# A change to a kernel

A Trainium2 kernel in raw Bass. Each change is traced through the code before it is run; then its result is given, and at the end why.

## The inputs

From the reference program:

~~~python
kernel_name = 'mk_gps_d1_gnn_r8_33d41a'
~~~

The reference program's inputs, by name, type and shape:

~~~text
x: float32 [6250, 256]
src: int32 [100000]
dst: int32 [100000]
L0_gnn_W: float32 [256, 256]
L0_mix_wq: float32 [256, 256]
L0_mix_bq: float32 [256]
L0_mix_wk: float32 [256, 256]
L0_mix_bk: float32 [256]
L0_mix_wv: float32 [256, 256]
L0_mix_bv: float32 [256]
L0_mix_wo: float32 [256, 256]
L0_mix_bo: float32 [256]
L0_ffn_Wr: float32 [256, 8]
L0_ffn_br: float32 [8]
L0_ffn_ln_g: float32 [8, 256]
L0_ffn_ln_b: float32 [8, 256]
L0_ffn_W1: float32 [8, 256, 1024]
L0_ffn_b1: float32 [8, 1024]
L0_ffn_W2: float32 [8, 1024, 256]
L0_ffn_b2: float32 [8, 256]
~~~

## The kernel

This version passes the check below. Parts that the changes do not touch are left out, as marked.

~~~python
import concourse.bass as bass
from concourse import mybir
from contextlib import ExitStack
F32, BF16, I32, I16 = mybir.dt.float32, mybir.dt.bfloat16, mybir.dt.int32, mybir.dt.int16
ALU = mybir.AluOpType
ACT = mybir.ActivationFunctionType
AX = mybir.AxisListType
P = 128
N_NODES = 6250
D = 256
KD = D // P
NT = -(-N_NODES // P)
LAST = N_NODES - (NT - 1) * P
# ... lines 14 to 44 left out
CPAD = CG * P
E = 8
TOPK = 2
H = 1024
# ... lines 49 to 55 stand in the diff
PC = 14
assert EC % NT == 0 and SORTN % (8 * GSTEPS) == 0 and NT % 4 == 1 and ST % 2 == 1
CT_DVE = 14
HG = 4
# ... lines 60 to 63 left out
assert PICKS % PC == 0 and PC % 2 == 0 and (PICKS // PC) % 2 == 1 and ST % 4 == 1
# ... lines 65 to 67 left out
        self.eng, self.sem, self.count = eng, sem, 0
    def add(self, ins):
        self.count += 1
        return ins.then_inc(self.sem, 1)
    def sync(self):
        self.eng.wait_ge(self.sem, self.count)
    def link(self, ins):
        self.add(ins)
        self.sync()
def when(eng, tick, sem, value):
    if not isinstance(value, int):
        eng.wait_ge(sem, value)
        eng.sem_inc(tick, 1)
    elif value > 0:
        eng.wait_ge(sem, value)
def tiles(eng, body, slots=2):
    for t in range(slots):
        body(t, t)
    with eng.Fori(1, NT // slots) as i:
# ... lines 87 to 90 left out
def gps_layer(nc, x, src, dst, src_rest, dst_rest, gnn_w, wq, bq, wkv, bkv, wo, bo,
              wr, br, ln_gT, ln_bT, w1, b1, w2, b2, out):
    ctx = ExitStack()
    with ctx:
        def sb(name, words, dt=F32):
            return ctx.enter_context(nc.sbuf_tensor(name, [P, words], dt))
        def sem(name):
            return ctx.enter_context(nc.semaphore(name))
        def dram(name, shape, dt):
            return nc.dram_tensor(name, shape, dt, kind="Internal").ap()
        table = dram("table", [NT * P, D], F32)
# ... lines 102 to 108 stand in the diff
        ACC = sb("ACC", (NT + 1) * D)
        CONST = sb("CONST", 4 * P)
        SMALL = sb("SMALL", 27 * 50)
        BIG = sb("BIG", 5650)
        S1, S2 = KD * NT * P, NT * D
        def piece(area, at, n, dt=F32):
            words = n if dt in (F32, I32) else (n + 1) // 2
            ap = area[:, at:at + words]
            return ap if dt == F32 else ap.bitcast(dt)
        def grid(area, at, a, b, dt=F32):
            return piece(area, at, a * b, dt).rearrange("p (a b) -> p a b", b=b)
        ident, iota, tri, ones = (CONST[:, k * P:(k + 1) * P] for k in range(4))
        acc = grid(ACC, 0, NT + 1, D)
        def small(k, n=NT, dt=F32):
            return piece(SMALL, 50 * k, n, dt)
        rstd, nmr, mask, dinv, junk = (small(k) for k in range(5))
        gate0, gate1 = small(5), small(6)
        bqc, pcol = small(9, KD), piece(SMALL, 452, 1)
        g_s, b_s = grid(SMALL, 454, KD, E), grid(SMALL, 470, KD, E)
        col = [small(k, 50) for k in range(10, 24)]
        sdeg, dinv2, var2 = small(7), small(8), small(0)
        stat_in, stat_root = grid(SMALL, 1000, 2, 50), grid(SMALL, 1100, 2, 50)
        unscale, rstd2, nmr2 = small(1), small(25), small(26)
        q_all = grid(W1A, 0, KD, NT * P)
        xr = grid(W2A, 0, NT, D)
        oh_lo = [grid(W1A, S1 + s * 1416, P, HB, BF16) for s in range(2)]
        oh_hi = [grid(W1A, S1 + s * 1416 + HB * P // 2, NT, HB, BF16) for s in range(2)]
        digits = grid(W2A, S2 + 1400, P, HB, BF16)
        bias3 = W1A[0:3, S1 + 2832:S1 + 2832 + 3 * D // 2].bitcast(BF16)
        ones_b = W1A[0:3, S1 + 3216:S1 + 3216 + P // 2].bitcast(BF16)
        bias_in3 = ACC[0:3, 0:3 * D]
        bias_rest = ACC[0:3, 3 * D:6 * D]
        bias_parts = [ACC[0:3, 6 * D + k * 3 * D // 2:6 * D + (k + 1) * 3 * D // 2].bitcast(BF16) for k in range(3)]
        bias_pick = [ACC[0:3, 12 * D + k:12 * D + k + 1] for k in range(3)]
        wkv_s, gw_s, wq_s = grid(BIG, 0, KD, 2 * D), grid(BIG, 1024, KD, D), grid(BIG, 1536, KD, D)
        xn = [piece(BIG, 2048 + 256 * s, D) for s in range(2)]
        xnT = [grid(BIG, 2560 + 256 * s, KD, P) for s in range(2)]
        ka, kb, kc = (piece(BIG, 3072 + 256 * k, D) for k in range(3))
        vbuf = grid(BIG, 3840, KD, P + 1)
        srcI, dstI, packed = (piece(W2A, S2 + k * EC, EC, I32) for k in range(3))
        group_of, lo_of, hi_of = (piece(W2A, S2 + 3 * EC + k * EC // 2, EC, BF16) for k in range(3))
        group_cmp = grid(W2A, S2 + 1000, CG, NGR - 1)
        row_no, row_place, *row_step = (piece(W2A, S2 + 1400 + NROWS * k, NROWS) for k in range(4))
# ... lines 152 to 154 left out
        stats_x = grid(BIG, 3072, NT, 6)
        zeros = W2A[:, S2 + 3528:S2 + 3528 + D]
        work = piece(BIG, 4098, SORTN)
        workI = piece(BIG, 4098, SORTN, I32)
        sorted_g, sorted_i = piece(BIG, 4962, GV), piece(BIG, 4962, GV, I32)
        stage_raw = [piece(BIG, 5034 + GV * s, GV, I32) for s in range(2)]
        row_at = [piece(BIG, 5178 + GR * s, GR, I32) for s in range(2)]
        row_all = piece(BIG, 5214, NROWS, I32)
        NF = SORTN - EC
        fill, fill_flat, fillI = grid(BIG, 5430, NGR, ROW - 1), piece(BIG, 5430, NF), piece(BIG, 5510, NF, I32)
        chunk_g = BIG[0:CG, 5440:5440 + P]
        chunk_w = BIG[0:CG, 5568:5568 + P // UNROLL]
        chunk_wI = BIG[0:CG, 5600:5600 + P // UNROLL].bitcast(I32)
        head_mask, wo_s = piece(W1A, S1, P), grid(W1A, S1 + P, KD, D)
        NH = P // DEPTH
        kv_ext = grid(W1A, S1 + 640, KD, P + NH)
        ksum = piece(W1A, S1 + 1152, KD)
        q_neg, q_exp, q_relu = (piece(W1A, S1 + 1200 + 256 * k, D) for k in range(3))
        mixed, mixedT = piece(W1A, S1 + 1968, D), grid(W1A, S1 + 2224, KD, P)
        q_den = piece(W1A, S1 + 2480, KD * NH)
        raw, src_u, dst_u, same = (piece(BIG, 1024 * k, CPAD, I32) for k in range(4))
        raw3 = grid(BIG, 0, CG, P, I32)
        lo_f, dst_f, same_f = piece(BIG, 1024, CPAD), piece(BIG, 2048, CPAD), piece(BIG, 3072, CPAD)
        G = [grid(BIG, UNROLL * D * s, UNROLL, D) for s in range(BATCHES)]
        dst_T, lo_neg = piece(W2A, S2, CHUNKS, I32), piece(W2A, S2 + CHUNKS, CHUNKS)
        OH = [grid(area, at, UNROLL, GN) for area, at in ((BIG, 4098), (W2A, S2 + 2 * CHUNKS))]
        group_row = W2A[0:1, S2 + 2976:S2 + 2976 + CPAD // UNROLL].bitcast(I32)
        iota2 = piece(W2A, S2 + 3232, GN)
        idx_s = [piece(W2A, S2 + 3784 + UNROLL * s, UNROLL, I32) for s in range(BATCHES)]
        NE = NT * E
        R0 = KD * H * 4 + E * D
        logits, pick0, pick1, both, tmp, rank, totals, runs = (grid(W1A, R0 + NE * k, NT, E) for k in range(8))
        xs2 = [grid(BIG, 512 * s, 2, D) for s in range(4)]
        x2T = [grid(BIG, 2048 + 512 * s, 2 * KD, P) for s in range(4)]
        wr_s, br_s = grid(BIG, 5448, KD, E), piece(BIG, 5464, E)
        stats2 = grid(BIG, 5150, NT, 6)
        expert_m8 = grid(BIG, 4192, NT, E)
        exp_tot, exp_tiles, exp_base, slot_e, exp_i = (piece(BIG, 4592 + 16 * k, E) for k in range(5))
        expI = piece(BIG, 4680, E, I32)
        pc_digits = grid(BIG, 0, P, PC, BF16)
        pc_at = [grid(BIG, 896 * (1 + s), P, PC, BF16) for s in range(2)]
        pc_tile = [grid(BIG, 2688 + 736 * s, ST, PC, BF16) for s in range(2)]
# ... lines 197 to 207 stand in the diff
        b2_all = piece(W1A, KD * H * 4, E * D)
# ... lines 209 to 217 stand in the diff
        consts_ready = sem("consts_ready")
        pads_set = sem("pads_set")
        edges_in, x_in_s, weights_in = sem("edges_in"), sem("x_in"), sem("weights_in")
        cleared_edges = sem("cleared_edges")
# ... lines 222 to 245 left out
        x2T_ps, x2T_ready, logit_ps = sem("x2T_ps"), sem("x2T_ready"), sem("logit_ps")
        res_ready, pc_rows = sem("res_ready"), sem("pc_rows")
        pick_ready, gap_ready, gap_exp, ranks_ps, places_ready = (
            sem("pick_ready"), sem("gap_ready"), sem("gap_exp"), sem("ranks_ps"), sem("places_ready"))
# ... lines 250 to 261 stand in the diff
            sp.dma_start(srcI[:, 0:FULL], src).then_inc(edges_in, 16)
            sp.dma_start(dstI[:, 0:FULL], dst).then_inc(edges_in, 16)
            sp.wait_ge(pads_set, 1)
            with nc.allow_non_contiguous_dma(reason="one edge per partition"):
# ... lines 266 to 270 left out
            sp.dma_start(xr[0:LAST, NT - 1, :], x[(NT - 1) * P:N_NODES, :]).then_inc(x_in_s, 16)
            sp.dma_start(wkv_s, wkv.rearrange("(k p) n -> p k n", p=P)).then_inc(weights_in, 16)
            sp.dma_start(gw_s, gnn_w.rearrange("(k p) n -> p k n", p=P)).then_inc(weights_in, 16)
            sp.dma_start(wq_s, wq.rearrange("(k p) n -> p k n", p=P)).then_inc(weights_in, 16)
            sp.dma_start(bqc, bq).then_inc(weights_in, 16)
            sp.wait_ge(consts_ready, 1)
# ... lines 277 to 282 stand in the diff
                sp.wait_ge(table_ready, k + 1)
                ts_ = slice(k * TPART, (k + 1) * TPART)
                sp.dma_start(table.rearrange("(t p) d -> p t d", p=P)[:, ts_, :], acc[:, ts_, :]).then_inc(table_out, 16)
            sp.dma_start(wo_s, wo.rearrange("(k p) n -> p k n", p=P)).then_inc(wo_in, 16)
# ... lines 287 to 298 left out
            sp.dma_start(b2_all, b2.rearrange("e (o n) -> o (e n)", o=1).to_broadcast([P, E * D])).then_inc(b2_in, 16)
            sp.wait_ge(cleared_edges, 16)
            sp.wait_ge(added, BATCHES * STEPS * UNROLL)
            for j in range(NPAIR):
                n = min(2, NT - 2 * j)
                sp.wait_ge(xs_ready, 2 * j + n)
                sp.dma_start(token_x[2 * j * P:(2 * j + n) * P, :].rearrange("(t p) d -> p t d", p=P), xs2[j % 4][:, 0:n, :]
                             ).then_inc(xs_out[j % 4], 16)
            sp.dma_start(W2A[:, :].rearrange("p (e c n) -> p e c n", e=E, c=KH),
# ... lines 308 to 314 left out
            def expert_of(t):
                return nc.sync.value_load(expert_row[0:1, bass.ds(t, 1)], min_val=0, max_val=E - 1)
            def load_w1(t, s):
                e = expert_of(t)
                when(sp, tk_s, hid_ps, t - 3)
# ... lines 320 to 346 stand in the diff
            ch.add(pool.memset(zeros, 0.0))
            ch.sync()
            pool.sem_inc(consts_ready, 1)
            ch.add(pool.memset(ident, 0.0))
# ... lines 351 to 354 left out
            ch.add(pool.iota(pcol, pattern=[[0, 1]], base=0, channel_multiplier=1, allow_small_or_imprecise_dtypes=True))
            ch.add(pool.iota(junk, pattern=[[0, NT]], base=SLOTS, channel_multiplier=1, allow_small_or_imprecise_dtypes=True))
            ch.sync()
            ch.add(pool.affine_select(out=ident, in_=ident, compare_op=ALU.not_equal, fill=1.0, base=0,
# ... lines 359 to 361 left out
            ch.add(pool.affine_select(out=mask[:, NT - 1:NT], in_=mask[:, NT - 1:NT], compare_op=ALU.is_ge, fill=0.0,
                                      base=LAST - 1, pattern=[[0, 1]], channel_multiplier=-1))
            ch.sync()
            pool.sem_inc(consts_ready, 1)
            ch.add(pool.memset(ones_b, 1.0))
            for k in range(3):
                ch.add(pool.tensor_scalar(bias_pick[k], pcol[0:3, :], float(k), None, ALU.is_equal, ALU.bypass))
# ... lines 369 to 379 left out
            pool.sem_inc(bias3_ready, 1)
# ... lines 381 to 383 left out
            for g in range(1, NBK):
                ch.link(pool.tensor_scalar(row_step[g % 2], row_no, col[4][:, g:g + 1], col[3][:, g:g + 1], ALU.is_ge, ALU.mult))
                ch.link(pool.tensor_tensor(row_place, row_place, row_step[g % 2], ALU.add))
            ch.link(pool.tensor_copy(row_all, row_place))
            pool.sem_inc(rows_ready, 1)
            pool.wait_ge(cleared_edges, 16)
            def scatter_group(g, s):
                when(pool, tk_g, stage_ready, g + 1)
                for j in range(GR):
                    pool.indirect_dma_start(edge_rows, bass.IndirectOffsetOnAxis(ap=row_at[s][:, j:j + 1], axis=0),
                                            stage_raw[s][:, ROW * j:ROW * (j + 1)], None).then_inc(scat[s], 16)
            with pool.Fori(0, NG // 2) as i:
# ... lines 396 to 398 left out
            def gather_batch(n, h):
                when(pool, tk_g, idx_ready, n + 1)
                for u in range(UNROLL):
                    if u % 2 == 0:
                        when(pool, tk_g, seg, (n - BATCHES) * UNROLL + u + 2)
                    pool.indirect_dma_start(G[h][:, u, :], None, table,
                                            bass.IndirectOffsetOnAxis(ap=idx_s[h][:, u:u + 1], axis=0)).then_inc(gath[h][u // 2], 16)
            for h in range(BATCHES):
                gather_batch(h, h)
            with pool.Fori(1, STEPS) as i:
                for h in range(BATCHES):
# ... lines 410 to 432 stand in the diff
            def tt(o, a, b, op):
                return dve.tensor_tensor(o, a, b, op)
            def ts(o, a, s1, op0, s2=None, op1=ALU.bypass):
                return dve.tensor_scalar(o, a, s1, s2, op0, op1)
# ... lines 437 to 442 left out
            dve.sem_inc(pads_set, 1)
# ... lines 444 to 453 left out
            dve.sem_inc(group_of_ready, 1)
            ch.link(tt(packed, srcI, dstI, ALU.is_equal))
# ... lines 456 to 458 left out
            ch.link(dve.scalar_tensor_tensor(out=lo_of, in0=packed, scalar=float(2 * P), in1=dstI, op0=ALU.mult, op1=ALU.add))
            cnt, need, nrow, off_step, rs, nch, cb, off, t0 = col[0:9]
            nI = small(19, 50, I32)
            with dve.Fori(0, CT_DVE // 7) as i:
                for u in range(7):
                    t = i * 7 + u
                    dve.tensor_scalar(eq_scratch[u % 2], group_of, iota[:, bass.ds(t, 1)], None, ALU.is_equal, ALU.add,
                                      accum_out=cnt[:, bass.ds(t, 1)])
                    if u != 0:
                        dve.drain()
# ... lines 469 to 471 left out
            ch.link(ts(nI[:, 0:NGR], cnt[:, 0:NGR], float(ROW - 1), ALU.add))
            ch.link(ts(nI[:, 0:NGR], nI[:, 0:NGR], ROW.bit_length() - 1, ALU.logical_shift_right))
            ch.link(dve.tensor_copy(nrow[:, 0:NGR], nI[:, 0:NGR]))
            ch.add(dve.scalar_tensor_tensor(out=need[:, 0:NGR], in0=nrow[:, 0:NGR], scalar=float(ROW), in1=cnt[:, 0:NGR],
                                            op0=ALU.mult, op1=ALU.subtract))
            ch.link(dve.reduce_sum(t0[:, 0:1], nrow[:, 0:NGR], axis=AX.X))
            ch.link(ts(nrow[:, NGR:NBK], t0[:, 0:1], -1.0, ALU.mult, float(NROWS), ALU.add))
            dve.sem_inc(counts_ready, 1)
            for j in range(ROW - 1):
                ch.add(ts(fill[:, :, j], need[:, 0:NGR], float(j), ALU.is_gt))
            ch.add(ts(t0[:, 0:NGR], iota[:, 0:NGR], -1.0, ALU.mult, float(NGR), ALU.add))
# ... lines 483 to 485 left out
            ch.add(ts(fill_flat[:, 0:nf], fill_flat[:, 0:nf], -1.0, ALU.mult, float(NGR), ALU.add))
            ch.add(dve.memset(fill_flat[:, nf:NF], float(NGR)))
            ch.sync()
            ch.link(ts(fillI, fill_flat, float(GN * ((1 << CODE) + 1)), ALU.mult))
            ch.add(ts(workI[:, EC:SORTN], fillI, MASK, ALU.bitwise_xor, FLAG, ALU.bitwise_or))
            dve.wait_ge(prefix_ready, 1)
            nb = slice(0, NBK)
            ch.link(ts(nI[:, nb], B[6][:, 64:64 + NBK], float(RPC - 1), ALU.add))
# ... lines 494 to 499 left out
            ch.link(dve.scalar_tensor_tensor(out=off[:, nb], in0=cb[:, nb], scalar=float(RPC), in1=rs[:, nb],
# ... lines 501 to 503 left out
            dve.sem_inc(offsets_ready, 1)
# ... lines 505 to 517 left out
            def onehots(t, s):
# ... lines 519 to 522 left out
                tt(oh_hi[s], digits[:, 0:NT, :], hi, ALU.is_equal).then_inc(oh_ready, 1)
            def sort_group(g, s, first, hist):
                for u in range(GSTEPS):
                    eight = sorted_g[:, 8 * u:8 * u + 8]
                    dve.max(eight, work)
                    dve.drain()
# ... lines 529 to 531 left out
                    dve.drain()
# ... lines 533 to 536 left out
                dve.tensor_copy(row_at[s], row_all[:, bass.ds(g * GR, GR)]).then_inc(stage_ready, 1)
                dve.drain()
            dve.wait_ge(x_in_s, 32)
            with dve.Fori(0, NT // 7) as i:
                for u in range(7):
                    t = i * 7 + u
                    dve.bn_stats(stats_x[:, bass.ds(t, 1), :], xr[:, bass.ds(t, 1), :]).then_inc(bn_done, 1)
# ... lines 544 to 546 left out
            dve.sem_inc(std_in, 1)
# ... lines 548 to 550 left out
            dve.sem_inc(norm_ready, 1)
# ... lines 552 to 559 left out
            dve.sem_inc(cgroup_ready, 1)
# ... lines 561 to 576 left out
            dve.sem_inc(cgroup_row, 1)
            ch.link(ts(col[9][:, 0:NT], B[5][:, 0:NT], 1.0, ALU.add))
            dve.sem_inc(std_in, 1)
# ... lines 580 to 599 left out
            dve.sem_inc(kvbd_ready, 1)
            def divide(t):
# ... lines 602 to 606 left out
                dve.drain()
                dve.reciprocal(q_den, q_den)
                dve.drain()
                tt(mixed.rearrange("p (g h d) -> p g h d", g=KD, h=NH), res[:, :, 0:P].rearrange("p g (h d) -> p g h d", h=NH),
                   den.unsqueeze(3).to_broadcast([P, KD, NH, DEPTH]), ALU.mult).then_inc(q_mixed, 1)
            def add_attention(t):
                dve.drain()
# ... lines 614 to 617 left out
            def add_inputs(t):
                dve.drain()
# ... lines 620 to 630 left out
            dve.sem_inc(unpacked, 1)
# ... lines 632 to 637 left out
            dve.sem_inc(unp_out, 1)
# ... lines 639 to 641 left out
            def add_sums(n):
                word = groups_of(n)
                for u in range(UNROLL):
# ... lines 645 to 647 left out
                    dve.drain()
# ... lines 649 to 673 left out
            dve.drain()
            dve.wait_ge(q_added, NT)
            def statistics(g):
                for t in g:
                    dve.bn_stats(stats2[:, t:t + 1, :], acc[:, t:t + 1, :])
                dve.drain()
            def variances(g):
                part = slice(g.start, g.stop)
                st6, n = stats2[:, part, :], len(g)
                sums, dm, var = small(18)[:, part], small(19)[:, part], var2[:, part]
# ... lines 684 to 686 left out
                dve.drain()
                dve.scalar_tensor_tensor(out=dm, in0=dm, scalar=0.25, in1=dm, op0=ALU.mult, op1=ALU.mult)
                dve.drain()
                dve.scalar_tensor_tensor(out=var, in0=var, scalar=1.0 / D, in1=dm, op0=ALU.mult, op1=ALU.add)
                dve.drain()
                tt(var, var, dinv2[:, part], ALU.mult)
                dve.drain()
                ts(stat_in[:, 1, part], var, LN_EPS, ALU.add)
                ts(stat_in[:, 0, part], var, 1.0 + LN_EPS, ALU.mult, LN_EPS * LN_EPS, ALU.add)
                dve.drain()
                dve.sem_inc(std_in, 1)
            def scales(k, g):
                part = slice(g.start, g.stop)
                dve.wait_ge(std_out, k + 3)
                dve.reciprocal(rstd2[:, part], stat_root[:, 0, part])
                dve.drain()
                tt(rstd2[:, part], rstd2[:, part], dinv[:, part], ALU.mult)
                dve.drain()
                dve.scalar_tensor_tensor(out=nmr2[:, part], in0=small(18)[:, part], scalar=-0.5, in1=rstd2[:, part],
                                         op0=ALU.mult, op1=ALU.mult)
                dve.drain()
                dve.sem_inc(norm2_ready, 1)
            statistics(LGROUPS[0])
            variances(LGROUPS[0])
            for k, g in enumerate(LGROUPS):
# ... lines 712 to 719 left out
            ch.link(ts(slot_e, iota[:, 0:E], -float(E), ALU.add))
# ... lines 721 to 727 left out
            for k, (top, pick) in enumerate(((best, pick0), (second, pick1))):
                ch.link(dve.tensor_reduce(top, logits, axis=AX.X, op=ALU.max))
                ch.link(tt(tmp, logits, top.unsqueeze(2).to_broadcast(full), ALU.is_equal))
                ch.link(tt(tmp, tmp, expert_m8, ALU.mult))
                ch.link(dve.tensor_reduce(which, tmp, axis=AX.X, op=ALU.min))
                ch.link(tt(pick, expert_m8, which.unsqueeze(2).to_broadcast(full), ALU.is_equal))
# ... lines 734 to 737 left out
            dve.sem_inc(pick_ready, 1)
            ch.link(tt(second, second, best, ALU.subtract))
            dve.sem_inc(gap_ready, 1)
# ... lines 741 to 752 left out
            ch.link(ts(expI, exp_tot, float(P - 1), ALU.add))
# ... lines 754 to 757 left out
            ch.link(ts(slot_e[:, 0:E - 1], exp_i[:, 0:E - 1], pcol, ALU.is_le))
            ch.link(dve.reduce_sum(exp_tot[:, 0:1], slot_e[:, 0:E - 1], axis=AX.X))
            ch.link(dve.tensor_copy(slot_eI, exp_tot[:, 0:1]))
            dve.sem_inc(slot_e_ready, 1)
            ch.link(ts(exp_base, exp_base, float(P), ALU.mult))
# ... lines 763 to 766 left out
            for c, pick in enumerate((pick0, pick1)):
                pf = col[13][:, 0:NT]
                ch.link(tt(tmp, rank, pick, ALU.mult))
                ch.link(dve.tensor_reduce(pf, tmp, axis=AX.X, op=ALU.add))
                ch.link(tt(pf, pf, mask, ALU.mult))
                ch.link(tt(pf, pf, junk, ALU.add))
                if c:
                    ch.link(dve.scalar_tensor_tensor(out=pf, in0=inv, scalar=float(P), in1=pf, op0=ALU.mult, op1=ALU.add))
                ch.link(dve.tensor_copy(slotI[:, c * NT:(c + 1) * NT], pf))
            for s in range(4):
# ... lines 777 to 783 stand in the diff
            ch.add(ts(digitI, slotI, P - 1, ALU.bitwise_and))
            ch.add(dve.tensor_copy(pc_digits, iota.unsqueeze(2).to_broadcast([P, P, PC])))
            ch.sync()
            ch.link(dve.tensor_copy(slot_at, digitI))
            ch.link(ts(digitI, slotI, 7, ALU.logical_shift_right))
            ch.link(dve.tensor_copy(slot_tile, digitI))
            def slot_digits(g, s):
                def cols(a, rows):
                    return a[:, bass.ds(g * PC, PC)].unsqueeze(1).to_broadcast([P, rows, PC])
                when(dve, tk_v, pc_used, g - 1)
                tt(pc_at[s], pc_digits, cols(slot_at, P), ALU.is_equal)
                tt(pc_tile[s], pc_digits[:, 0:ST, :], cols(slot_tile, ST), ALU.is_equal)
                dve.drain()
                dve.sem_inc(pc_ready, 1)
                tt(pc_tokens[s][:, 0:ST, :], pc_tile[s], cols(pick_col, ST), ALU.mult)
                dve.drain()
                dve.sem_inc(pc_ready, 1)
# ... lines 801 to 827 stand in the diff
                e = expert_of(t)
                when(dve, tk_v, xsT_ps, t + 1)
                when(dve, tk_v, hid_ps, t - 1)
                for k in range(KD):
                    last = ts(x_inT[s][:, k, :], B[6][:, s * D + k * P:s * D + (k + 1) * P], g_s[:, k, bass.ds(e, 1)], ALU.mult,
                              b_s[:, k, bass.ds(e, 1)], ALU.add)
                last.then_inc(xsT_ready, 1)
# ... lines 835 to 870 stand in the diff
            def cp(o, i, fn=ACT.Copy, **kw):
                return nc.scalar.activation(o, i, fn, **kw)
            act.wait_ge(group_of_ready, 1)
            for k in range(NGR - CT_DVE + 1):
                cp(sign_scratch[k % 2], group_of, ACT.Sign, bias=sign_bias[:, k:k + 1], accum_out=signs[:, k:k + 1])
                if k:
                    act.drain()
            act.sem_inc(signs_ready, 1)
# ... lines 879 to 882 left out
            def normalize(t, s):
                when(act, tk_a, t_ready, t - 1)
                xt = xr[:, bass.ds(t, 1), :].rearrange("p o d -> p (o d)")
                cp(xn[s], xt, ACT.Identity, scale=rstd[:, bass.ds(t, 1)], bias=nmr[:, bass.ds(t, 1)]).then_inc(xn_ready, 1)
            def transposed(t, s):
                when(act, tk_a, t_ready, t + 1)
                when(act, tk_a, hq_ready, t - 1)
                cp(xnT[s], B[0][:, s * D:(s + 1) * D].rearrange("p (g n) -> p g n", g=KD)).then_inc(xnT_ready, 1)
            def keys_values(t):
                when(act, tk_a, kv_ready, t + 1)
                when(act, tk_a, kv_done, t)
                cp(ka, B[1][:, 0:D], ACT.Relu, scale=-1.0)
                cp(kc, B[1][:, 0:D], ACT.Relu)
                act.drain()
                cp(kb, ka, ACT.Exp, scale=-1.0)
                m = mask[:, bass.ds(t, 1)]
# ... lines 899 to 901 left out
                act.drain()
                act.sem_inc(kvfm_ready, 1)
            def features_queries(t):
                when(act, tk_a, hq_ready, t + 1)
                cp(acc[:, bass.ds(t, 1), :].rearrange("p o d -> p (o d)"), B[2][:, 0:D])
                for g in range(KD):
                    last = cp(q_all[:, g, bass.ds(t * P, P)], B[2][:, D + g * P:D + (g + 1) * P], ACT.Identity,
# ... lines 909 to 919 left out
            with act.Fori(1, NT // 2) as i:
# ... lines 921 to 927 left out
            def query_terms(t, part):
                qt = q_all[:, :, bass.ds(t * P, P)]
                g3 = lambda a: a.rearrange("p (g n) -> p g n", g=KD)
                if part == 0:
                    when(act, tk_a, q_ps, t)
                    cp(g3(q_neg), qt, ACT.Relu, scale=-1.0)
                elif part == 1:
                    cp(g3(q_relu), qt, ACT.Relu)
                else:
                    act.drain()
                    cp(q_exp, q_neg, ACT.Exp, scale=-1.0).then_inc(q_terms, 1)
            def transposed_mix(t):
                when(act, tk_a, q_mixedT_ps, t + 1)
                when(act, tk_a, q_out, t)
                cp(mixedT, B[4][:, 0:D].rearrange("p (g n) -> p g n", g=KD)).then_inc(q_mixedT, 1)
            def indices(n, h):
                for half in gath[h]:
                    when(act, tk_a, half, (n - h) * (32 // BATCHES))
                act.copy(idx_s[h], dst_T[:, bass.ds(n * UNROLL, UNROLL)]).then_inc(idx_ready, 1)
            def onehots(n, h):
                when(act, tk_a, seg, (n - 1) * UNROLL)
                for u in range(UNROLL):
                    cp(OH[h % 2][:, u, :], iota2, ACT.Abs, bias=lo_neg[:, bass.ds(n * UNROLL + u, 1)])
                act.drain()
# ... lines 952 to 963 left out
            with act.Fori(1, NT) as i:
                index_step(i)
            index_step(NT)
            with act.Fori(NT + 1, STEPS - 1) as i:
# ... lines 968 to 980 left out
            def roots(k):
                part = slice(LGROUPS[k].start, LGROUPS[k].stop)
                act.wait_ge(std_in, k + 3)
                cp(stat_root[:, :, part], stat_in[:, :, part], ACT.Sqrt).then_inc(std_out, 1)
            roots(0)
            for k, g in enumerate(LGROUPS):
                act.wait_ge(norm2_ready, k + 1)
                for t in g:
# ... lines 989 to 992 left out
                    cp(xs2[j % 4][:, t % 2, :], acc[:, t, :], ACT.Identity, scale=rstd2[:, t:t + 1], bias=nmr2[:, t:t + 1]
# ... lines 994 to 1001 left out
            cp(gate1, col[11][:, 0:NT], ACT.Exp).then_inc(gap_exp, 1)
            for g in range(PICKS // PC):
# ... lines 1004 to 1006 left out
                cp(pc_tokens[g % 2][:, ST:2 * ST, :], pc_tile[g % 2], scale=row_1).then_inc(pc_rows, 1)
            for t in range(NT):
                last = cp(acc[:, t, :], acc[:, t, :], scale=dinv[:, t:t + 1])
            last.then_inc(res_ready, 1)
            act.wait_ge(lnb_in, 48)
            act.wait_ge(slot_e_in, 16)
            def expert(t, s):
                e = nc.scalar.value_load(expert_row[0:1, bass.ds(t, 1)], min_val=0, max_val=E - 1)
                when(act, tk_a, hid_ps, t + 1)
                when(act, tk_a, y_ps, t - 1)
                for c in range(KH):
# ... lines 1018 to 1045 stand in the diff
            pe.wait_ge(consts_ready, 2)
            pe.wait_ge(counts_ready, 1)
            mm(B[6][:, 0:NBK], tri, col[2][:, 0:NBK], start=True, stop=True)
            mm(B[6][:, 64:64 + NBK], ones, col[2][:, 0:NBK], start=True, stop=True).then_inc(prefix_ready, 1)
            pe.wait_ge(bias3_ready, 1)
            pe.wait_ge(weights_in, 64)
            zb = zeros.bitcast(BF16)
            mm(B[3][:, 0:P + 1], zeros[:, 0:P], zeros[:, 0:P + 1], start=True, stop=False)
            mm(B[4][:, 0:P + 1], zeros[:, 0:P], zeros[:, 0:P + 1], start=True, stop=False)
            mm(B[5][:, 0:NT], zb[:, 0:P], zb[:, 0:NT], start=True, stop=False)
            def transpose_x(t, s):
                when(pe, tk_t, xn_ready, t + 1)
                when(pe, tk_t, xnT_ready, t - 1)
                for k in range(KD):
                    last = nc.tensor.transpose(B[0][:, s * D + k * P:s * D + (k + 1) * P], xn[s][:, k * P:(k + 1) * P], ident)
                last.then_inc(t_ready, 1)
            def keys_values(t, s):
                when(pe, tk_t, xnT_ready, t + 1)
                when(pe, tk_t, kvfm_ready, t)
# ... lines 1065 to 1068 left out
            def features_queries(t, s):
                when(pe, tk_t, proj_out, t)
# ... lines 1071 to 1077 left out
            def sum_kv(t):
                when(pe, tk_t, kvfm_ready, t + 1)
# ... lines 1080 to 1091 left out
            def histogram(t, s):
                when(pe, tk_t, oh_ready, t + 1)
# ... lines 1094 to 1099 left out
            with pe.Fori(HG // 2, NT // 2) as i:
# ... lines 1101 to 1105 left out
            mm(B[3][:, 0:P + 1], zeros[:, 0:P], zeros[:, 0:P + 1], start=False, stop=True)
            mm(B[4][:, 0:P + 1], zeros[:, 0:P], zeros[:, 0:P + 1], start=False, stop=True)
            mm(B[5][:, 0:NT], zb[:, 0:P], zb[:, 0:NT], start=False, stop=True).then_inc(sums_done, 1)
            pe.wait_ge(cgroup_ready, 1)
            nc.tensor.transpose(B[6][0:CG, 128:256], col[10][:, 0:CG], ident).then_inc(cgroup_T, 1)
            pe.wait_ge(unpacked, 1)
            for k in range(4):
                f = (dst_f, lo_f)[k // 2]
                for j in range(4):
                    c = (k % 2) * 4 + j
                    last = nc.tensor.transpose(B[k][:, j * P:(j + 1) * P], f[:, c * P:(c + 1) * P], ident)
# ... lines 1117 to 1127 left out
            def transpose_mix(t):
                when(pe, tk_t, q_mixed, t + 1)
                for g in range(KD):
                    last = nc.tensor.transpose(B[4][:, g * P:(g + 1) * P], mixed[:, g * P:(g + 1) * P], ident)
                last.then_inc(q_mixedT_ps, 1)
            def mix_out(t):
                when(pe, tk_t, q_mixedT, t + 1)
                when(pe, tk_t, q_added, t)
# ... lines 1136 to 1139 left out
            def sum_chunks(n, h):
                when(pe, tk_t, onehot_ready, n + 1)
                for u in range(UNROLL):
                    when(pe, tk_t, added, (n - 1) * UNROLL + u + 1)
                    if u % 2 == 0:
                        when(pe, tk_t, gath[h][u // 2], (n - h) * (32 // BATCHES) + 32)
# ... lines 1146 to 1162 left out
            with pe.Fori(1, NT) as i:
                sum_step(i)
            sum_step(NT)
            with pe.Fori(NT + 1, STEPS) as i:
# ... lines 1167 to 1169 left out
            def transpose_x2(j):
# ... lines 1171 to 1174 left out
                for k in range(n * KD):
                    last = nc.tensor.transpose(B[j % 4][:, k * P:(k + 1) * P], xs2[j % 4][:, k // KD, k % KD * P:(k % KD + 1) * P], ident)
# ... lines 1177 to 1194 left out
            mm(B[5][:, 0:2 * ST], zero_row[:, 0:P], zero_row[:, 0:2 * ST], start=True, stop=False)
            for g in range(PICKS // PC):
                pe.wait_ge(pc_ready, 2 * g + 2)
                pe.wait_ge(pc_rows, g + 1)
                for c in range(PC):
# ... lines 1200 to 1205 stand in the diff
                return nc.tensor.value_load(expert_row[0:1, bass.ds(t, 1)], min_val=0, max_val=E - 1)
            def inputs(t, s):
                when(pe, tk_t, xs_in[s], (t - s) * 4 + 16)
                when(pe, tk_t, xsT_ready, t - 1)
                for k in range(KD):
                    last = nc.tensor.transpose(B[6][:, s % 2 * D + k * P:s % 2 * D + (k + 1) * P],
                                               x_in[s][:, k * P:(k + 1) * P], ident)
                last.then_inc(xsT_ps, 1)
            def first_product(t, s4):
                s = s4 % 2
                when(pe, tk_t, xsT_ready, t + 1)
                when(pe, tk_t, w1_in[s4], (t - s4) * 4 + 16)
                when(pe, tk_t, hid_ready, t - 1)
                for c in range(KH):
                    for k in range(KD):
                        last = mm(B[2 * s + c // 4][:, c % 4 * P:(c % 4 + 1) * P], w1_buf[s4][:, k, c * P:(c + 1) * P],
                                  x_inT[s][:, k, :], start=k == 0, stop=k == KD - 1)
# ... lines 1223 to 1229 stand in the diff
                              start=k == 0, stop=k == KH - 1)
                last.then_inc(y_ps, 1)
            def step(t, s):
                if not isinstance(t, int) or t + 1 < ST:
                    first_product(t + 1, (s + 1) % 4)
# ... lines 1235 to 1240 stand in the diff
            step(0, 0)
            with pe.Fori(0, ST // 4 - 1) as i:
                for u in range(4):
                    step(i * 4 + 1 + u, (1 + u) % 4)
            for t in range(ST - 4, ST):
                step(t, t % 4)
def kernel(x, src, dst, L0_gnn_W, L0_mix_wq, L0_mix_bq, L0_mix_wk, L0_mix_bk, L0_mix_wv, L0_mix_bv, L0_mix_wo,
# ... lines 1248 to 1253 left out
    arrays = {
# ... lines 1255 to 1257 left out
        "wkv": np.concatenate([np.asarray(L0_mix_wk), np.asarray(L0_mix_wv)], axis=1),
# ... lines 1259 to 1266 left out
    out = nc.dram_tensor("out_dram", (N_NODES, D), F32, kind="ExternalOutput").ap()
# ... lines 1268 to 1270 left out
~~~

## The check

Each version is built for the chip and then run in the instruction-level simulator with its race detector on. The run must end, and the outputs must be finite and agree with the reference within bounds. A version can fail by a data race, a semaphore race, a deadlock, NaN or inf, wrong values, a read of memory that it has not written, or a refusal by the build. The simulator fills memory that was never written with NaN and refuses most reads of bytes that still belong to an earlier tile. The race detector takes semaphore waits and drains, with what follows from them, as order. Queue order serves between TensorE's matmuls and transposes, except in the row-tile case below; on another engine it does not order a compute instruction's write after an earlier compute instruction's read, whatever the distance. It also counts as data races, when nothing orders them, two engines on one PSUM bank and 32-partition quadrant, reads included; two matmuls from different row tiles of one tiling mode into one bank and quadrant; and two Pool instructions in which different Q7 cores both read or both write the same 16 partitions, the cores being counted from each operand's start partition. A wait on an engine's compute instruction covers its earlier compute instructions. Most reads of SBUF or PSUM bytes last written under another tensor's name are refused, padding included.

## Change 1, to the kernel above

~~~diff
--- before.py
+++ after.py
@@ -49,7 +49,6 @@
 KH = H // P
 ST = (N_NODES * TOPK - E) // P + E
 SLOTS = ST * P
-OPARTS = [slice(a, b) for a, b in zip((0, 3, 8, 15, 22, 29, 36, 42, 46), (3, 8, 15, 22, 29, 36, 42, 46, NT))]
 LGROUPS = [range(a, b) for a, b in zip((0, 6, 16, 32), (6, 16, 32, NT))]
 NPAIR = (NT + 1) // 2
 PICKS = TOPK * NT
@@ -102,7 +101,8 @@
         edge_rows = dram("edge_rows", [CPAD * RPC, ROW], I32)
         chunk_groups = dram("chunk_groups", [CPAD // UNROLL], I32)
         token_x = dram("token_x", [NT * P, D], F32)
-        pick_y = dram("pick_y", [PICKS * P + 2 * P, D], F32)
+        sums = dram("sums", [(NT + 1) * P, D], F32)
+        gates = dram("gates", [(PICKS + 1) * P, 1], F32)
         slot_experts = dram("slot_experts", [P], I32)
         W1A = sb("W1A", E * KD * H)
         W2A = sb("W2A", E * KH * D)
@@ -197,11 +197,11 @@
         pc_tokens = [grid(W1A, R0 + 8 * NE + 1472 * s, 2 * ST, PC, BF16) for s in range(2)]
         slotI, digitI = piece(BIG, 4900, PICKS, I32), piece(BIG, 5000, PICKS, I32)
         slot_at, slot_tile, pick_col = (piece(BIG, 5100 + 50 * k, PICKS, BF16) for k in range(3))
-        row_1, dump_row = piece(BIG, 5250, 1), piece(BIG, 5251, 1)
+        row_1, dump_row, dump_pick = piece(BIG, 5250, 1), piece(BIG, 5251, 1), piece(BIG, 5252, 1)
         zero_row = BIG[0:1, 5260:5260 + ST].bitcast(BF16)
-        row_f, tok_f, unused, unused_at, parity = (piece(BIG, 110 * k, ST) for k in range(5))
-        slot_token, x_idx = piece(SMALL, 700, ST, I32), [piece(SMALL, 810 + s, 1, I32) for s in range(4)]
-        slot_row, y_idx = piece(SMALL, 0, ST, I32), [piece(SMALL, 814 + s, 1, I32) for s in range(4)]
+        row_f, tok_f, unused, unused_at, pick_f = (piece(BIG, 1600 + 110 * k, ST) for k in range(5))
+        gates_T = BIG[0:NT, 5376:5376 + TOPK * P]
+        slot_token, slot_row, slot_pick = piece(SMALL, 700, ST, I32), piece(SMALL, 0, ST, I32), piece(SMALL, 490, ST, I32)
         slot_eI = piece(BIG, 4690, 1, I32)
         b1_s = piece(SMALL, 600, E * KH)
         w1_buf = [grid(W1A, KD * H * s, KD, H) for s in range(4)]
@@ -209,9 +209,9 @@
         x_in = [piece(area, at + 256 * s, D) for area, at in ((BIG, 0), (SMALL, 820)) for s in range(2)]
         x_inT = [grid(BIG, 512 + 256 * s, KD, P) for s in range(2)]
         hidT = [grid(BIG, 3072 + H * s, KH, P) for s in range(2)]
-        y_out = [piece(BIG, 5120, D), piece(ACC, NT * D, D)]
+        y_out = [piece(BIG, 5120, D), piece(BIG, 5376, D)]
+        y_plain, slot_gate = piece(BIG, 1024, D), piece(BIG, 1280, ST)
         expert_row = tri[0:1, 0:P].bitcast(I32)
-        y_first, y_second = grid(W1A, 0, NT, D), grid(W2A, 0, NT, D)
         B = [ctx.enter_context(nc.psum_tensor(f"B{k}", [P, 512], F32)) for k in range(8)]
         tk_v, tk_a, tk_t, tk_g, tk_s = (sem(n) for n in ("tk_v", "tk_a", "tk_t", "tk_g", "tk_s"))
         dve_steps, act_steps, pool_steps = sem("dve_steps"), sem("act_steps"), sem("pool_steps")
@@ -250,12 +250,12 @@
         slot_e_ready, slot_e_out, slot_e_in = sem("slot_e_ready"), sem("slot_e_out"), sem("slot_e_in")
         xs_ready, xs_out = sem("xs_ready"), [sem(f"xs_out{s}") for s in range(4)]
         pc_ready, pc_used, tokens_ps, slots_ready, zero_ready = sem("pc_ready"), sem("pc_used"), sem("tokens_ps"), sem("slots_ready"), sem("zero_ready")
-        x_idx_ready = sem("x_idx_ready")
+        gates_ready, gates_T_ps, gates_T_ready, gates_out = sem("gates_ready"), sem("gates_T_ps"), sem("gates_T_ready"), sem("gates_out")
+        rows_known, gate_in, sums_set = sem("rows_known"), [sem(f"gate_in{s}") for s in range(4)], sem("sums_set")
         xs_in, xsT_ps, xsT_ready = [sem(f"xs_in{s}") for s in range(4)], sem("xsT_ps"), sem("xsT_ready")
         hid_ps, hid_ready = sem("hid_ps"), sem("hid_ready")
-        y_ps, y_ready, y_sent = sem("y_ps"), sem("y_ready"), [sem("y_sent0"), sem("y_sent1")]
-        y_idx_ready, picks_in, o_ready, o_sent = (
-            sem("y_idx_ready"), [sem(f"picks_in{k}") for k in range(len(OPARTS))], sem("o_ready"), sem("o_sent"))
+        y_ps, y_free, y_ready, y_sent = sem("y_ps"), sem("y_free"), sem("y_ready"), [sem("y_sent0"), sem("y_sent1")]
+        o_sent = sem("o_sent")
         block = ctx.enter_context(nc.Block())
         @block.sync
         def _(sp):
@@ -277,6 +277,7 @@
             sp.dma_start(edge_rows.rearrange("(p a) r -> p (a r)", p=P).rearrange("p (m z) -> p m z", z=D),
                          zeros.bitcast(I32).rearrange("p (m z) -> p m z", m=1).to_broadcast([P, CPAD * P // P // D, D])
                          ).then_inc(cleared_edges, 16)
+            sp.dma_start(gates.rearrange("(c p) o -> c (p o)", p=P)[PICKS:PICKS + 1, :], zeros[0:1, 0:P]).then_inc(gates_out, 16)
             sp.wait_ge(cgroup_row, 1)
             sp.dma_start(chunk_groups.rearrange("(j p) -> j p", p=P // UNROLL), chunk_wI).then_inc(cgroup_out, 16)
             for k in range(TPARTS):
@@ -320,27 +321,20 @@
                 sp.dma_start(w1_buf[s], w1[bass.ds(e, 1), :, :].rearrange("o (k p) n -> p (o k) n", p=P)).then_inc(w1_in[s], 16)
             for t in range(4):
                 load_w1(t, t)
+            sp.wait_ge(gates_T_ready, 1)
+            sp.dma_start(gates[0:PICKS * P, :].rearrange("(c t p) o -> t c (p o)", c=TOPK, t=NT),
+                         gates_T.rearrange("t (c p) -> t c p", c=TOPK)).then_inc(gates_out, 16)
+            sp.wait_ge(res_ready, 1)
+            sp.dma_start(sums.rearrange("(t p) d -> p t d", p=P), acc).then_inc(sums_set, 16)
             with sp.Fori(1, ST // 4) as i:
                 for s in range(4):
                     load_w1(i * 4 + s, s)
             load_w1(ST - 1, 0)
             sp.wait_ge(y_sent[0], 16 * (ST // 2 + 1))
             sp.wait_ge(y_sent[1], 16 * (ST // 2))
-            def by_tile(rows, first, tiles_):
-                a, b = tiles_.start, min(tiles_.stop, NT - 1)
-                parts = [(slice(0, P), slice(a, b), rows[first + a * P:first + b * P, :])]
-                if tiles_.stop == NT:
-                    parts.append((slice(0, LAST), slice(b, NT), rows[first + b * P:first + b * P + LAST, :]))
-                return parts
-            for k, part in enumerate(OPARTS):
-                for first, y in ((0, y_first), (NT * P, y_second)):
-                    for p, t, rows in by_tile(pick_y, first, part):
-                        sp.dma_start(y[p, t, :], rows.rearrange("(t p) d -> p t d", t=t.stop - t.start)).then_inc(picks_in[k], 16)
-            for k, part in enumerate(OPARTS):
-                sp.wait_ge(o_ready, k + 1)
-                for p, t, rows in by_tile(out, 0, part):
-                    sp.dma_start(rows.rearrange("(t p) d -> p t d", t=t.stop - t.start), y_first[p, t, :]).then_inc(o_sent, 16)
-            sp.wait_ge(o_sent, 16 * (len(OPARTS) + 1))
+            sp.dma_start(out.rearrange("(p a) d -> p (a d)", p=125), sums[0:N_NODES, :].rearrange("(p a) d -> p (a d)", p=125)
+                         ).then_inc(o_sent, 16)
+            sp.wait_ge(o_sent, 16)
         @block.gpsimd
         def _(pool):
             ch = Chain(pool, pool_steps)
@@ -410,23 +404,35 @@
                     gather_batch(i * BATCHES + h, h)
             for s in range(4):
                 pool.wait_ge(xs_out[s], 16 * ((NPAIR + 3 - s) // 4))
-            def gather_x(t, s):
-                when(pool, tk_g, x_idx_ready, t + 1)
-                pool.indirect_dma_start(x_in[s], None, token_x,
-                                        bass.IndirectOffsetOnAxis(ap=x_idx[s], axis=0)).then_inc(xs_in[s], 16)
-            def scatter_y(t, s):
-                when(pool, tk_g, y_idx_ready, t + 1)
-                when(pool, tk_g, y_ready, t + 1)
-                pool.indirect_dma_start(pick_y, bass.IndirectOffsetOnAxis(ap=y_idx[s], axis=0),
-                                        y_out[s % 2], None).then_inc(y_sent[s % 2], 16)
-            for t in range(5):
-                gather_x(t, t % 4)
-            with pool.Fori(0, ST // 4 - 1) as i:
-                for s in range(4):
-                    scatter_y(i * 4 + s, s)
-                    gather_x(i * 4 + s + 5, (s + 1) % 4)
-            for t in range(ST - 5, ST):
-                scatter_y(t, t % 4)
+            def gather_x(t):
+                if t >= 4:
+                    pool.wait_ge(xsT_ps, t - 3)
+                pool.indirect_dma_start(x_in[t % 4], None, token_x,
+                                        bass.IndirectOffsetOnAxis(ap=slot_token[:, t:t + 1], axis=0)).then_inc(xs_in[t % 4], 16)
+            def gather_gate(t):
+                pool.indirect_dma_start(slot_gate[:, t:t + 1], None, gates,
+                                        bass.IndirectOffsetOnAxis(ap=slot_pick[:, t:t + 1], axis=0)).then_inc(gate_in[t % 4], 16)
+            def scatter_y(t):
+                pool.wait_ge(y_ready, t + 1)
+                if t >= 1:
+                    pool.wait_ge(y_sent[(t - 1) % 2], 16 * ((t + 1) // 2))
+                pool.indirect_dma_start(sums, bass.IndirectOffsetOnAxis(ap=slot_row[:, t:t + 1], axis=0),
+                                        y_out[t % 2], None, compute_op=ALU.add).then_inc(y_sent[t % 2], 16)
+            pool.wait_ge(slots_ready, 1)
+            for t in range(4):
+                gather_x(t)
+            pool.wait_ge(rows_known, 1)
+            pool.wait_ge(gates_out, 32)
+            for t in range(3):
+                gather_gate(t)
+            gather_x(4)
+            pool.wait_ge(sums_set, 16)
+            for t in range(ST):
+                scatter_y(t)
+                if t + 3 < ST:
+                    gather_gate(t + 3)
+                if t + 5 < ST:
+                    gather_x(t + 5)
         @block.vector
         def _(dve):
             ch = Chain(dve, dve_steps)
@@ -777,7 +783,8 @@
                 dve.wait_ge(xs_out[s], 16 * ((NPAIR + 3 - s) // 4))
             ch.add(dve.tensor_copy(pick_col, iota[:, 0:PICKS]))
             ch.add(ts(row_1, pcol, 1.0, ALU.add))
-            ch.add(ts(dump_row, pcol, float(PICKS * P + 1), ALU.add))
+            ch.add(ts(dump_row, pcol, float(NT * P + 1), ALU.add))
+            ch.add(ts(dump_pick, pcol, float(PICKS * P + 1), ALU.add))
             ch.add(dve.memset(zero_row, 0.0))
             ch.sync()
             dve.sem_inc(zero_ready, 1)
@@ -801,27 +808,31 @@
             dve.wait_ge(slot_e_out, 16)
             for g in range(PICKS // PC):
                 slot_digits(g, g % 2)
-            dve.wait_ge(tokens_ps, 1)
-            ch.link(ts(row_f, B[5][:, 0:ST], float(P), ALU.mult))
-            ch.link(tt(row_f, row_f, B[5][:, ST:2 * ST], ALU.add))
-            ch.add(dve.memset(parity[:, 0:ST:2], 0.0))
-            ch.add(dve.memset(parity[:, 1:ST:2], float(P)))
-            ch.link(ts(unused, row_f, 0.0, ALU.is_equal))
-            ch.add(dve.scalar_tensor_tensor(out=unused_at, in0=parity, scalar=dump_row, in1=unused, op0=ALU.add, op1=ALU.mult))
-            ch.add(ts(row_f, row_f, -1.0, ALU.add))
-            ch.sync()
-            ch.link(tt(row_f, row_f, unused_at, ALU.add))
-            ch.add(dve.tensor_copy(slot_row, row_f))
-            ch.add(ts(tok_f, row_f, float(NT * P), ALU.is_ge, -float(NT * P), ALU.mult))
-            ch.sync()
-            ch.link(tt(tok_f, tok_f, row_f, ALU.add))
-            ch.link(ts(tok_f, tok_f, float(NT * P - 1), ALU.min))
-            ch.link(dve.tensor_copy(slot_token, tok_f))
-            dve.sem_inc(slots_ready, 1)
             dve.wait_ge(gap_exp, 1)
             ch.link(ts(gate0, gate1, 1.0, ALU.add))
             ch.link(dve.reciprocal(gate0, gate0))
             ch.link(tt(gate1, gate1, gate0, ALU.mult))
+            dve.sem_inc(gates_ready, 1)
+            dve.wait_ge(tokens_ps, 1)
+            ch.link(ts(row_f, B[5][:, 0:ST], float(P), ALU.mult))
+            ch.link(tt(row_f, row_f, B[5][:, ST:2 * ST], ALU.add))
+            ch.add(ts(tok_f, row_f, float(NT * P + 1), ALU.is_ge, -float(NT * P), ALU.mult))
+            ch.add(ts(unused, row_f, 0.0, ALU.is_equal))
+            ch.add(ts(pick_f, row_f, -1.0, ALU.add))
+            ch.sync()
+            ch.link(tt(tok_f, tok_f, pick_f, ALU.add))
+            ch.link(ts(row_f, tok_f, 0.0, ALU.max))
+            ch.link(dve.tensor_copy(slot_token, row_f))
+            dve.sem_inc(slots_ready, 1)
+            ch.add(dve.scalar_tensor_tensor(out=tok_f, in0=unused, scalar=dump_row, in1=tok_f, op0=ALU.mult, op1=ALU.add))
+            ch.add(dve.scalar_tensor_tensor(out=pick_f, in0=unused, scalar=dump_pick, in1=pick_f, op0=ALU.mult, op1=ALU.add))
+            ch.sync()
+            ch.add(dve.tensor_copy(slot_row, tok_f))
+            ch.add(dve.tensor_copy(slot_pick, pick_f))
+            ch.sync()
+            dve.sem_inc(rows_known, 1)
+            dve.wait_ge(gates_T_ps, 1)
+            dve.tensor_copy(gates_T, B[6][0:NT, 0:TOPK * P]).then_inc(gates_T_ready, 1)
             def expert_of(t):
                 return nc.vector.value_load(expert_row[0:1, bass.ds(t, 1)], min_val=0, max_val=E - 1)
             def inputs(t, s):
@@ -835,36 +846,28 @@
             def outputs(t, s):
                 e = expert_of(t)
                 when(dve, tk_v, y_ps, t + 1)
-                when(dve, tk_v, y_sent[s], (t - s) * 8)
-                tt(y_out[s], B[7][:, 0:D], b2_all[:, bass.ds(e * D, D)], ALU.add).then_inc(y_ready, 1)
+                tt(y_plain, B[7][:, 0:D], b2_all[:, bass.ds(e * D, D)], ALU.add).then_inc(y_free, 1)
+                dve.drain()
+                when(dve, tk_v, gate_in[s], (t - s) * 4 + 16)
+                when(dve, tk_v, y_sent[s % 2], (t - s % 2) * 8)
+                ts(y_out[s % 2], y_plain, slot_gate[:, bass.ds(t, 1)], ALU.mult).then_inc(y_ready, 1)
+                dve.drain()
             def step(t, s):
                 if not isinstance(t, int) or t + 2 < ST:
-                    inputs(t + 2, s)
+                    inputs(t + 2, s % 2)
                 outputs(t, s)
             dve.wait_ge(slot_e_in, 16)
             dve.wait_ge(lnb_in, 48)
             dve.wait_ge(b2_in, 16)
             inputs(0, 0)
             inputs(1, 1)
-            for t in range(3):
-                step(t, t % 2)
-            with dve.Fori(1, ST // 2 - 1) as i:
-                step(i * 2 + 1, 1)
-                step(i * 2 + 2, 0)
-            for t in range(ST - 2, ST):
-                step(t, t % 2)
-            def weigh(t, y, gate, onto):
-                return dve.scalar_tensor_tensor(out=y_first[:, t, :], in0=y[:, t, :], scalar=gate[:, t:t + 1], in1=onto[:, t, :],
-                                                op0=ALU.mult, op1=ALU.add)
-            dve.wait_ge(res_ready, 1)
-            for k, part in enumerate(OPARTS):
-                dve.wait_ge(picks_in[k], 32 if part.stop < NT else 64)
-                for t in range(part.start, part.stop):
-                    weigh(t, y_first, gate0, acc)
-                dve.drain()
-                for t in range(part.start, part.stop):
-                    last = weigh(t, y_second, gate1, y_first)
-                last.then_inc(o_ready, 1)
+            for t in range(4):
+                step(t, t)
+            with dve.Fori(1, ST // 4 - 1) as i:
+                for s in range(4):
+                    step(i * 4 + s, s)
+            for t in range(ST - 5, ST):
+                step(t, t % 4)
         @block.scalar
         def _(act):
             ch = Chain(act, act_steps)
@@ -1018,28 +1021,13 @@
                     last = cp(hidT[s][:, c, :], B[2 * s + c // 4][:, c % 4 * P:(c % 4 + 1) * P], ACT.Gelu,
                               bias=b1_s[:, bass.ds(e * KH + c, 1)])
                 last.then_inc(hid_ready, 1)
-            def index(t, s):
-                when(act, tk_a, xsT_ps, t - 3)
-                act.copy(x_idx[s], slot_token[:, bass.ds(t, 1)]).then_inc(x_idx_ready, 1)
-            def y_index(t, s):
-                when(act, tk_a, y_sent[s % 2], (t - s % 2) * 8 - 16)
-                act.copy(y_idx[s], slot_row[:, bass.ds(t, 1)]).then_inc(y_idx_ready, 1)
-            act.wait_ge(slots_ready, 1)
-            for t in range(4):
-                index(t, t)
-            index(4, 0)
             for t in range(4):
                 expert(t, t % 2)
-                y_index(t, t)
-                index(t + 5, (t + 1) % 4)
             with act.Fori(1, ST // 4 - 1) as i:
                 for s in range(4):
                     expert(i * 4 + s, s % 2)
-                    y_index(i * 4 + s, s)
-                    index(i * 4 + s + 5, (s + 1) % 4)
             for t in range(ST - 5, ST):
                 expert(t, t % 2)
-                y_index(t, t % 4)
         @block.tensor
         def _(pe):
             mm = nc.tensor.matmul
@@ -1200,6 +1188,10 @@
                     last = mm(B[5][:, 0:2 * ST], pc_at[g % 2][:, :, c], pc_tokens[g % 2][:, :, c], start=False, stop=False)
                 last.then_inc(pc_used, 1)
             mm(B[5][:, 0:2 * ST], zero_row[:, 0:P], zero_row[:, 0:2 * ST], start=False, stop=True).then_inc(tokens_ps, 1)
+            pe.wait_ge(gates_ready, 1)
+            for c, gate in enumerate((gate0, gate1)):
+                last = nc.tensor.transpose(B[6][0:NT, c * P:(c + 1) * P], gate, ident)
+            last.then_inc(gates_T_ps, 1)
             pe.wait_ge(slot_e_in, 16)
             pe.wait_ge(w2_in, 16)
             def expert_of(t):
@@ -1223,7 +1215,7 @@
                 last.then_inc(hid_ps, 1)
             def second_product(t, s):
                 e = expert_of(t)
-                when(pe, tk_t, y_ready, t)
+                when(pe, tk_t, y_free, t)
                 when(pe, tk_t, hid_ready, t + 1)
                 for k in range(KH):
                     last = mm(B[7][:, 0:D], hidT[s][:, k, :], W2A[:, bass.ds(e * (KH * D) + k * D, D)],
@@ -1235,6 +1227,7 @@
                 if not isinstance(t, int) or t + 2 < ST:
                     inputs(t + 2, (s + 2) % 4)
                 second_product(t, s % 2)
+            pe.wait_ge(gates_T_ready, 1)
             inputs(0, 0)
             first_product(0, 0)
             inputs(1, 1)
~~~

### Trace

1. The hunks in order.
 - OPARTS goes.
 - DRAM `pick_y` becomes `sums` and `gates`.
 - BIG and SMALL aliases move: `dump_pick`, `row_f..pick_f` at BIG 1600, `gates_T` and `y_out[1]` at BIG 5376, `y_plain` 1024, `slot_gate` 1280, `slot_pick` SMALL 490.
 - Semaphores: `gates_*`, `rows_known`, `gate_in`, `sums_set`, `y_free` come; index, `picks_in` and `o_ready` go.
 - SP gains a zero DMA into `gates`, the `gates_T` and `sums` stores, and one DRAM-to-DRAM output; the per-part loads and stores go.
 - Pool is unrolled with gather_x, gather_gate and an accumulating scatter_y.
 - DVE reorders the slot arithmetic, copies `gates_T`, weighs each tile by its gate; the final weigh loops go.
 - ACT loses `index`, `y_index` and its `slots_ready` wait.
 - PE transposes the gates into B[6], waits `gates_T_ready`, and uses `y_free`.

2. Constants: NT=49, LAST=106, PICKS=98, ST=12492//128+8=105, NT*P=6272, PICKS*P=12544. `sums` has 6400 rows, `gates` 12672.

3. Are the row numbers right? B[5] gives tile*128 and p+1, so `row_f` is row+1, or 0 if unused. Row 6272 gives 6273, `is_ge 6273` subtracts 6272, and `tok_f` is 0. Unused: `tok_f`=-1, the max gives token 0, `slot_row` = -1+6273+p = 6272+p, at most 6399; `slot_pick` = 12544+p, at most 12671, the zeroed tail. All in bounds.

4. Does one accumulating scatter repeat a row? The Trainium skill's DMA page says a repeated row keeps one addend. A tile serves one expert, a token picks an expert once, and unused slots hit distinct dump rows. Between scatters, t=1 waits `y_sent[0]`≥16, t=2 `y_sent[1]`≥16, t=3 `y_sent[0]`≥32: each is the previous scatter's full count. The first follows `sums_set`. Ordered.

5. Pool against DVE. gather_gate(0..2) precede scatter 0 and gather_gate(t+3) follows scatter_y(t), so gate t is always issued before `y_ready` t+1 is needed. DVE waits `(t-s)*4+16`: t=0 16, t=4 32, t=100 416, t=104 432. A refill on the same semaphore comes only after scatter t+1, past DVE's wait. gather_x(t+5) waits `xsT_ps`≥t+2, which PE reaches in step t before its second product. For t=4 it waits 1, from `inputs(0, 0)`. No cycle.

6. Loops: DVE runs 0..3, then i=1..24 giving 4..99, then 100..104. `inputs(t + 2, s % 2)` stops at 104. SP waits 53*16 and 52*16, matching the even and odd tiles.

7. PSUM. Gate transposes write B[6][0:49,0:256] after `gates_ready`; DVE reads after `gates_T_ps`; PE waits `gates_T_ready` before `inputs(0, 0)`. In steps, first_product(t+1) waits `xsT_ready`≥t+2 before inputs(t+2) writes B[6], so no bank is shared. B[7]: second_product(t) waits `y_free`≥t, raised by the only reader.

8. SBUF aliases. `gates_T` and `y_out[1]` share BIG 5376..5632: Pool waits `gates_out`≥32 before any gate gather, and DVE waits `gate_in[1]` before writing `y_out[1]`, so the store has read it. `slot_gate` and `row_f` lie over `pc_at`, whose PE reads end at `tokens_ps`. `x_in[0..1]` ends at 512, away from the later `tok_f` arithmetic at 1600. `slot_pick` 490..595 lies past `b_s` (ends 486) and before `b1_s` at 600. `y_plain` has a drain on each side. ACT without `slots_ready` still waits `hid_ps`, which follows all of DVE's setup.

9. `acc` tile 49 goes to `sums`. Is it written? Its producers are in omitted lines; the printed code does not decide it. Only the dump rows would carry its values, never the output; but the `sums` store reads the whole tile, so the check would refuse it if it were unwritten.

10. The `gates` DRAM layout "(c t p) o -> t c (p o)" matches `slot_pick`. The tail comes from the new SP line `sp.dma_start(gates...[PICKS:PICKS + 1, :], zeros[0:1, 0:P]).then_inc(gates_out, 16)`. `zeros` is written before `consts_ready`≥1, so the source is initialised.

11. Who overwrites `zeros`? It is W2A[:, S2+3528 : S2+3784], S2=12544, so words 16072..16327. W2A has 8*8*256=16384 words, and `sp.dma_start(W2A[:, :].rearrange(...` writes them all, partition 0 included. What orders that write after the new DMA's read? Before it stand `sp.wait_ge(cleared_edges, 16)`, which covers the older DMA from `zeros`, and `sp.wait_ge(added, ...)`. The new DMA signals `gates_out` alone.

12. Where is `gates_out` awaited? Only in Pool, `pool.wait_ge(gates_out, 32)`, after `rows_known`. The second 16 comes from a store SP issues after W2A's load, so that wait cannot precede the load. The diff adds no other wait on it, and no omitted line could hold one, since the name is new.

13. Does an indirect chain close it? `cleared_edges` belongs to the DMA issued before the new one. The table stores are issued later on SP, and `added` depends on gathers from the table. The Trainium skill's DMA page says completion is not FIFO per issuing engine: copies may use different numbers of engines, so a later DMA's full count does not show that an earlier one on other engines finished. Thus the 512-byte read of partition 0 and the W2A write have no semaphore between them. A simulator that counted a queue's later completion as covering earlier DMAs would close the pair; the printed rule speaks of an engine's instructions.

14. Forecast. The arithmetic, accumulating scatters, PSUM and deadlock checks close. The open point is the `zeros` read against the weight load: in time it is far apart, so values should survive, but a race detector working from semaphore order should report it. A data race is the likeliest failure, with a pass possible if the detector credits the SP DMA queue with order.

Verdict before the run: it fails with a data race (chance of passing: 36 in 100).

### Result

The version passed the check.

## Why change 1 passed

A near version failed with a data race:

~~~text
RaceCondition: Single-core race (core 0)
WRITE(BIG) without proper synchronization with prior op READ(BIG) which is DVE instruction #1814, but this WRITE is only synchronized with DVE instructions through #1813. The current op is SDMA packets on SWDGE queue 0 (qPoolDynamic) engines 0,1,2,3,4,5,6,7,8,9,10,11,12,13,14,15 (#1096 on engine 0).
[cut]
~~~

From that version to this one:

~~~diff
--- before.py
+++ after.py
@@ -200,5 +200,5 @@
         row_1, dump_row, dump_pick = piece(BIG, 5250, 1), piece(BIG, 5251, 1), piece(BIG, 5252, 1)
         zero_row = BIG[0:1, 5260:5260 + ST].bitcast(BF16)
-        row_f, tok_f, unused, unused_at, pick_f = (piece(BIG, 110 * k, ST) for k in range(5))
+        row_f, tok_f, unused, unused_at, pick_f = (piece(BIG, 1600 + 110 * k, ST) for k in range(5))
         gates_T = BIG[0:NT, 5376:5376 + TOPK * P]
         slot_token, slot_row, slot_pick = piece(SMALL, 700, ST, I32), piece(SMALL, 0, ST, I32), piece(SMALL, 490, ST, I32)
~~~

The fragile place is the early release of the token gathers. DVE raises `slots_ready` once `slot_token` is written, then still reads scratch in `ch.add(dve.scalar_tensor_tensor(out=tok_f, in0=unused, ...` and the `pick_f` line and copies after it. Besides the `xs_out` waits, which do not cover these reads, Pool waits only `pool.wait_ge(slots_ready, 1)` before `gather_x(0)` and `gather_x(1)`, which fill BIG 0..512 (`x_in`).

The line that keeps this right is `piece(BIG, 1600 + 110 * k, ST)`: the scratch occupies 1600..2145, clear of `x_in`, `x_inT` (512..1024), `y_plain` (1024..1280) and `slot_gate` (1280..1385). The older `pc_at` there has been read by PE before `tokens_ps`.

The near version had `110 * k`: `tok_f` at 110..215 and `unused` at 220..325 lay under `x_in`, and `pick_f` at 440..545 partly under it. Its message is a Pool-queue DMA write to BIG, ordered with DVE only through #1813, against a read by #1814: likely one of the reads just after `slots_ready`. The rule is the check's: only semaphore waits and drains order them.

In the passing kernel before the change the scratch sat at BIG 0 too, but `slots_ready` came after the last scratch read. On a chip the near version's overwrite could corrupt row numbers (not run).

The trace in hindsight. Step 13 went wrong. It took "completion is not FIFO per issuing engine" to mean that no later DMA says anything about the `zeros` read. The DMA page's example is a later k = 1 DMA against an earlier k = 16 one. The reverse holds: each increment is a strongly ordered write, landing after every earlier write from that SDMA engine. The table stores `acc[:, ts_, :]` have 128 partitions on both sides, so k = 16, and SP issues them after the `gates` fill. Their full `table_out` count therefore covers the fill, hence its read of `zeros`. The gathers read that table, and SP waits `added` before the W2A load. That chain is the likely reason the detector stayed quiet; the gathers' own wait on `table_out` is not printed. Step 14's forecast of a race and the verdict rest on step 13 and fall with it.

Step 8 touched the real risk in one clause and never named the DVE reads after `slots_ready`. Step 5 is slightly off: `xsT_ps`≥t+2 is reached by `inputs(t+1)`, before PE's step t.

To carry over. When a semaphore is raised before its producer's last scratch reads, compare that scratch's word range with every buffer the released engine writes. Before calling an earlier DMA unordered, check whether a later awaited DMA from the same queue runs on all 16 engines.
